# A change to a kernel

A Trainium2 kernel in raw Bass. Each change is traced through the code before it is run; then its result is given, and at the end why.

## The inputs

From the reference program:

~~~python
kernel_name = 'mk_vit_tower_d1_tok_img768_r4_ecd18a'
~~~

The reference program's inputs, by name, type and shape:

~~~text
x: float32 [2, 32, 128, 128]
L0_tok_conv_w: float32 [128, 32, 8, 8]
L0_tok_conv_b: float32 [128]
L0_tok_ln1_g: float32 [2, 128]
L0_tok_ln1_b: float32 [2, 128]
L0_tok_qkv_w: float32 [2, 128, 1536]
L0_tok_out_w: float32 [2, 512, 128]
L0_tok_out_b: float32 [2, 128]
L0_tok_ln2_g: float32 [2, 128]
L0_tok_ln2_b: float32 [2, 128]
L0_tok_ff1_w: float32 [2, 128, 512]
L0_tok_ff1_b: float32 [2, 512]
L0_tok_ff2_w: float32 [2, 512, 128]
L0_tok_ff2_b: float32 [2, 128]
L0_tok_lnf_g: float32 [128]
L0_tok_lnf_b: float32 [128]
L0_tok_head_w: float32 [128, 192]
L0_tok_head_b: float32 [192]
L0_attn_W_qkv: float32 [192, 576]
L0_attn_W_out: float32 [192, 192]
L0_attn_b_out: float32 [192]
L0_ffn_w_fc: float32 [768, 192]
L0_ffn_b_fc: float32 [768]
L0_ffn_w_proj: float32 [192, 768]
L0_ffn_b_proj: float32 [192]
L0_ffn_alpha_e: float32 [3]
L0_ffn_alpha_r: float32 [3]
~~~

## The kernel

This version passes the check below. Parts that the changes do not touch are left out, as marked.

~~~python
from contextlib import ExitStack
import numpy as np
import concourse.bass as bass
from concourse import mybir
F32 = mybir.dt.float32
F32R = mybir.dt.float32r
ALU = mybir.AluOpType
ACT = mybir.ActivationFunctionType
AX_X = mybir.AxisListType.X
P = 128
IMAGES, LAYERS = 2, 2
CHANNELS, SIDE, PATCH = 32, 128, 8
TOKENS = (SIDE // PATCH) ** 2
TILES = TOKENS // P
D = 128
# ... lines 16 to 19 left out
FF = 512
# ... lines 21 to 23 left out
ECH = E // EC
# ... lines 25 to 28 left out
HMAX = 768
# ... lines 30 to 32 left out
SEG = 48
HSEG, ESEG = HMAX // SEG, E // SEG
# ... lines 35 to 41 stand in the diff
ROW, _at = {}, 0
for _name, _n in (("out_b", LAYERS * D), ("ff2_b", LAYERS * D), ("head_b", E), ("b_out", E), ("b_proj", E)):
    ROW[_name] = _at
    _at += _n
NROW = _at
# ... lines 47 to 53 stand in the diff
            return ctx.enter_context(nc.sbuf_tensor(name, shape, dt))
        def sem(name):
            return ctx.enter_context(nc.semaphore(name))
        def per_image(name, shape, dt=F32):
            return [sb(f"{name}{i}", shape, dt) for i in range(IMAGES)]
# ... lines 59 to 63 left out
        def col(name, n=0):
            at = P + KVW + COL[name][0] + n
# ... lines 66 to 71 stand in the diff
        qkw_parts = [parts(f"qkw{l}", [P, 2 * INNER]) for l in range(LAYERS)]
        ff1w_parts = [parts(f"ff1w{l}", [P, FF]) for l in range(LAYERS)]
        aqkvw = sb("aqkvw", [P, ECH, 3 * E])
        fcw = sb("fcw", [P, ECH, HMAX])
        aqkvw_parts = parts("aqkvw", [P, ECH, 3 * E])
        fcw_parts = parts("fcw", [P, ECH, HMAX])
# ... lines 78 to 98 left out
        def ff1w(l):
            return restw[l][:, PAIRS * D:PAIRS * D + FF]
# ... lines 101 to 103 left out
        def bias_row(name, n=0, width=D):
            at = ROW[name] + n * width
            return rows_sb[:, at:at + width]
# ... lines 107 to 110 left out
        stats = per_image("stats", [P, TILES, 9])
        stats3 = per_image("stats3", [P, TILES, 9])
        mv = per_image("mv", [P, TILES, 2])
        rstd = per_image("rstd", [P, TILES])
# ... lines 115 to 121 stand in the diff
        ksum = per_image("ksum", [P, PAIRS])
        rksum = per_image("rksum", [P, PAIRS])
        nqmax = per_image("nqmax", [P, TILES, HEADS])
        qsum = per_image("qsum", [P, TILES, HEADS])
# ... lines 126 to 155 left out
        bank = [ctx.enter_context(nc.psum_tensor(f"bank{i}", [P, 512], F32)) for i in range(8)]
        HROW_BANK = bank[6]
# ... lines 158 to 170 stand in the diff
        CW_BANK = [bank[2], bank[6], bank[3], bank[3]]
        TURNF_BANK = [bank[6], bank[4]]
        HEAD_BANK = [bank[2], bank[7]]
        TURN3_BANK = [bank[2], bank[0]]
# ... lines 175 to 181 left out
        AT3_BANK = [bank[5], bank[1]]
        ATT3_BANK = [bank[2], bank[7]]
        QK3_BANK = [(bank[5], bank[1]), (bank[3], bank[7])]
        PROJ3_BANK = [(bank[0], bank[3]), (bank[4], bank[5])]
# ... lines 186 to 192 stand in the diff
        centred3, centred_last, coefficients_ready, context3_done, context3_ready, context_block_ready_act = (
            sem(n) for n in ("centred3", "centred_last", "coefficients_ready", "context3_done", "context3_ready", "context_block_ready_act",))
        context_block_ready_dve, context_done, context_out_done, context_scaled_ready, conv_done, denominator3_ready = (
# ... lines 196 to 203 stand in the diff
            sem(n) for n in ("head_in_ready", "high3", "high4", "inverse3_ready", "k_done", "k_exp_ready",))
        k_inverse_ready, k_max_ready, k_tokens_act, k_tokens_dve, k_turned, key_weight_high = (
            sem(n) for n in ("k_inverse_ready", "k_max_ready", "k_tokens_act", "k_tokens_dve", "k_turned", "key_weight_high",))
        key_weight_low0, keys_of_y_done, keys_of_y_ready_act, keys_of_y_ready_dve, last_turned, low3 = (
            sem(n) for n in ("key_weight_low0", "keys_of_y_done", "keys_of_y_ready_act", "keys_of_y_ready_dve", "last_turned", "low3",))
        low4, mean1_ready, mean2_ready, mean3_ready, mean4_ready, mean_last_ready = (
            sem(n) for n in ("low4", "mean1_ready", "mean2_ready", "mean3_ready", "mean4_ready", "mean_last_ready",))
        moments1_done, moments2_done, moments3_done, moments4_done, moments_done, moments_last_done = (
            sem(n) for n in ("moments1_done", "moments2_done", "moments3_done", "moments4_done", "moments_done", "moments_last_done",))
        normalised2, normalised4, numerators3_done, out3_done, out_ready, phi3_exp_ready = (
            sem(n) for n in ("normalised2", "normalised4", "numerators3_done", "out3_done", "out_ready", "phi3_exp_ready",))
        phi3_plus_one_ready, phi3_ready, proj3_done, proj_masks_ready, q3_columns, q3_turned = (
            sem(n) for n in ("phi3_plus_one_ready", "phi3_ready", "proj3_done", "proj_masks_ready", "q3_columns", "q3_turned",))
        q_columns_act, q_done, q_exp_ready, q_inverse_ready, q_max_ready, q_normalised = (
            sem(n) for n in ("q_columns_act", "q_done", "q_exp_ready", "q_inverse_ready", "q_max_ready", "q_normalised",))
        q_shifted, q_sum_ready, q_turned, qk3_done, query_weight_high, rest_high3 = (
            sem(n) for n in ("q_shifted", "q_sum_ready", "q_turned", "qk3_done", "query_weight_high", "rest_high3",))
        rest_high4, turned3, turned4, v3_done, v3_ready, x_and_ff2_bias = (
# ... lines 222 to 227 stand in the diff
        stored = sem("stored")
        block = ctx.enter_context(nc.Block())
        @block.sync
        def _(sp):
            def load(dst, src, name):
                sp.dma_start(dst, src).then_inc(loaded[name], 16)
# ... lines 234 to 256 left out
            load(qkvw[0][:, 2 * INNER:], qkv_w[0][:, 2 * INNER:], "v0")
            load(aoutw[:], aout_w, "aout")
            load(restw[1][:], rest_w[1], "rest1")
            load(qkvw[1][:], qkv_w[1], "qkv1")
# ... lines 261 to 266 stand in the diff
            sp.wait_ge(out_ready, 3)
            store(1, 0)
# ... lines 269 to 272 left out
        def _(pe):
# ... lines 274 to 340 left out
            def attend(s, t, half):
                for c in (2 * half, 2 * half + 1):
                    mm = nc.tensor.matmul(ATT_BANK[s][t][:, 0:D], qT[:, t, c * P:(c + 1) * P], cw[:, c, :],
                                          start=(c == 0), stop=(c == PAIRS - 1))
                return mm
            def ff1_high(s, c):
                l, i = divmod(s, IMAGES)
                for part in range(2):
                    mm = nc.tensor.matmul(FF1_BANK[s][c // 2][:, (c % 2) * TOKENS:(c % 2 + 1) * TOKENS],
                                          ff1w_parts[l][part][:, c * P:(c + 1) * P], yT_hi[i][:],
                                          start=(part == 0), stop=False)
                return mm
# ... lines 353 to 481 left out
            pe.wait_ge(loaded["patches1b"], 16)
# ... lines 483 to 509 left out
            pe.wait_ge(loaded["v0"], 16)
# ... lines 511 to 527 left out
            pe.wait_ge(loaded["rest0"], 16)
# ... lines 529 to 538 left out
            attend(0, 0, 0).then_inc(attention_done, 1)
# ... lines 540 to 542 left out
            attend(0, 0, 1).then_inc(attention_done, 1)
            pe.wait_ge(k_tokens_act, 2)
            keys_of_y(1, 1).then_inc(keys_of_y_done, 1)
            pe.wait_ge(q_columns_act, 1)
            pe.wait_ge(q_shifted, 4)
            attend(0, 1, 0).then_inc(attention_done, 1)
            attend(0, 1, 1).then_inc(attention_done, 1)
# ... lines 550 to 560 left out
            pe.wait_ge(normalised2, 2)
# ... lines 562 to 580 stand in the diff
            pe.wait_ge(gelu_ready, 1)
            ff2(0, 0).then_inc(ff2_done, 1)
            ff1_low(0, 3).then_inc(ff1_done, 1)
            pe.wait_ge(gelu_ready, 2)
            ff2(0, 1).then_inc(ff2_done, 1)
            pe.wait_ge(normalised2, 4)
            turn(TURN2_BANK[1], xn[1]).then_inc(xn_turned, 1)
            pe.wait_ge(gelu_ready, 3)
# ... lines 589 to 595 stand in the diff
            ff1_high(1, 1)
            ff1_low(1, 1).then_inc(ff1_done, 1)
            ff1_high(1, 2)
            ff1_low(1, 2).then_inc(ff1_done, 1)
            ff1_high(1, 3)
            ff1_low(1, 3).then_inc(ff1_done, 1)
            pe.wait_ge(gelu_ready, 5)
            ff2(1, 0).then_inc(ff2_done, 1)
            pe.wait_ge(gelu_ready, 6)
            ff2(1, 1).then_inc(ff2_done, 1)
# ... lines 606 to 608 left out
            ff2(1, 2).then_inc(ff2_done, 1)
            pe.wait_ge(gelu_ready, 8)
            ff2(1, 3).then_inc(ff2_done, 1)
# ... lines 612 to 674 left out
            attend(2, 0, 0).then_inc(attention_done, 1)
            pe.wait_ge(context_scaled_ready, 12)
            attend(2, 0, 1).then_inc(attention_done, 1)
            pe.wait_ge(keys_of_y_ready_dve, 4)
            context(3, 0).then_inc(context_done, 1)
            pe.wait_ge(x_mid, 5)
            pe.wait_ge(q_columns_act, 3)
            attend(2, 1, 0).then_inc(attention_done, 1)
            attend(2, 1, 1).then_inc(attention_done, 1)
# ... lines 684 to 690 left out
            pe.wait_ge(loaded["head"], 16)
# ... lines 692 to 694 left out
            pe.wait_ge(normalised2, 6)
            turn(TURN2_BANK[2], xn[0]).then_inc(xn_turned, 1)
            pe.wait_ge(context_scaled_ready, 14)
            attend(3, 0, 0).then_inc(attention_done, 1)
            pe.wait_ge(context_scaled_ready, 16)
            attend(3, 0, 1).then_inc(attention_done, 1)
            pe.wait_ge(q_columns_act, 4)
            attend(3, 1, 0).then_inc(attention_done, 1)
            attend(3, 1, 1).then_inc(attention_done, 1)
            pe.wait_ge(ff_in_high, 3)
            ff1_high(2, 0)
            pe.wait_ge(ff_in_low, 3)
# ... lines 707 to 713 stand in the diff
            ff1_low(2, 3).then_inc(ff1_done, 1)
            pe.wait_ge(gelu_ready, 9)
            ff2(2, 0).then_inc(ff2_done, 1)
            pe.wait_ge(gelu_ready, 10)
            ff2(2, 1).then_inc(ff2_done, 1)
            pe.wait_ge(normalised2, 8)
            turn(TURN2_BANK[3], xn[1]).then_inc(xn_turned, 1)
            pe.wait_ge(gelu_ready, 11)
            ff2(2, 2).then_inc(ff2_done, 1)
            pe.wait_ge(gelu_ready, 12)
            ff2(2, 3).then_inc(ff2_done, 1)
            pe.wait_ge(ff_in_high, 4)
            ff1_high(3, 0)
            pe.wait_ge(ff_in_low, 4)
            ff1_low(3, 0).then_inc(ff1_done, 1)
            ff1_high(3, 1)
            ff1_high(3, 2)
            ff1_low(3, 1).then_inc(ff1_done, 1)
            pe.wait_ge(centred_last, 2)
            turn(TURNF_BANK[0], xn[0]).then_inc(last_turned, 1)
            ff1_low(3, 2).then_inc(ff1_done, 1)
# ... lines 735 to 738 left out
            ff1_low(3, 3).then_inc(ff1_done, 1)
            pe.wait_ge(gelu_ready, 14)
            ff2(3, 0).then_inc(ff2_done, 1)
            ff2(3, 1).then_inc(ff2_done, 1)
            pe.wait_ge(gelu_ready, 15)
            ff2(3, 2).then_inc(ff2_done, 1)
            pe.wait_ge(gelu_ready, 16)
            ff2(3, 3).then_inc(ff2_done, 1)
            pe.wait_ge(centred3, 2)
            turn3(TURN3_BANK[0], TURN3_REST_BANK[0], xn[0]).then_inc(turned3, 1)
# ... lines 749 to 754 left out
            turn(TURNF_BANK[1], xn[1]).then_inc(last_turned, 1)
# ... lines 756 to 767 left out
            turn3(TURN3_BANK[1], TURN3_REST_BANK[1], xn[1]).then_inc(turned3, 1)
# ... lines 769 to 779 left out
            pe.wait_ge(loaded["aout"], 16)
# ... lines 781 to 790 left out
            turn3(TURN4_BANK[0], TURN4_REST_BANK[0], xn[0]).then_inc(turned4, 1)
# ... lines 792 to 818 left out
            turn3(TURN4_BANK[1], TURN4_REST_BANK[1], xn[1]).then_inc(turned4, 1)
# ... lines 820 to 852 left out
        def _(dve):
# ... lines 854 to 867 left out
            def normalise(i, t, src, width):
                return nc.vector.tensor_scalar(xn[i][:, t, 0:width], src[i][:, t, 0:width], mv[i][:, t, 0:1],
                                               rstd[i][:, t:t + 1], ALU.subtract, ALU.mult)
            def centre(i, t, src, width):
                return nc.vector.tensor_scalar(xn[i][:, t, 0:width], src[i][:, t, 0:width], mv[i][:, t, 0:1], None,
                                               ALU.subtract)
            def widen_offset():
                return nc.vector.tensor_scalar(lnf_b_wide, ones[:, 0:P], col("lnf_b"), None, ALU.mult)
            def head_row_ready():
# ... lines 877 to 886 stand in the diff
            def k_max(s, b):
# ... lines 888 to 906 left out
            def evict(dst, src):
                return nc.vector.tensor_copy(dst, src)
# ... lines 909 to 1000 left out
            low_part(yT_lo[0][:], TURN1_BANK[0][:, 0:TOKENS], yT_hi[0][:]).then_inc(y_low, 1)
# ... lines 1002 to 1010 left out
            dve.wait_ge(loaded["mix"], 16)
# ... lines 1012 to 1044 left out
            low_part(yT_lo[1][:], TURN1_BANK[1][:, 0:TOKENS], yT_hi[1][:]).then_inc(y_low, 1)
# ... lines 1046 to 1075 left out
            add_attention(0, 0).then_inc(x_mid, 1)
            dve.wait_ge(attention_done, 4)
            add_attention(0, 1).then_inc(x_mid, 1)
            dve.wait_ge(x_mid, 1)
            moments(0, 0, x[0][:, 0, :]).then_inc(moments2_done, 1)
            dve.wait_ge(x_mid, 2)
            moments(0, 1, x[0][:, 1, :]).then_inc(moments2_done, 1)
            dve.wait_ge(moments2_done, 1)
# ... lines 1084 to 1099 stand in the diff
            moments(1, 0, x[1][:, 0, :]).then_inc(moments2_done, 1)
            dve.wait_ge(attention_done, 8)
            add_attention(1, 1).then_inc(x_mid, 1)
            dve.wait_ge(moments2_done, 3)
            mean_and_variance(1, 0, stats).then_inc(mean2_ready, 1)
            dve.wait_ge(x_mid, 4)
# ... lines 1106 to 1116 stand in the diff
            add_ff(0, 1).then_inc(x_new, 1)
            dve.wait_ge(x_new, 1)
            moments(0, 0, x[0][:, 0, :]).then_inc(moments1_done, 1)
            dve.wait_ge(x_new, 2)
# ... lines 1121 to 1134 left out
            low_part(yT_lo[0][:], TURN1_BANK[2][:, 0:TOKENS], yT_hi[0][:]).then_inc(y_low, 1)
            dve.wait_ge(ff2_done, 8)
            dve.wait_ge(x_and_ff2_bias, 2)
            add_ff(1, 0).then_inc(x_new, 1)
            add_ff(1, 1).then_inc(x_new, 1)
            dve.wait_ge(x_new, 3)
            moments(1, 0, x[1][:, 0, :]).then_inc(moments1_done, 1)
            dve.wait_ge(x_new, 4)
# ... lines 1143 to 1162 left out
            low_part(yT_lo[1][:], TURN1_BANK[3][:, 0:TOKENS], yT_hi[1][:]).then_inc(y_low, 1)
# ... lines 1164 to 1202 left out
            dve.wait_ge(attention_done, 10)
            add_attention(2, 0).then_inc(x_mid, 1)
            dve.wait_ge(x_mid, 5)
# ... lines 1206 to 1210 left out
            mean_and_variance(0, 0, stats).then_inc(mean2_ready, 1)
            dve.wait_ge(q_sum_ready, 8)
            q_inverse_sum(3, 1).then_inc(q_inverse_ready, 1)
            dve.wait_ge(attention_done, 12)
            add_attention(2, 1).then_inc(x_mid, 1)
            dve.wait_ge(context_done, 8)
            context_block(3).then_inc(context_block_ready_dve, 1)
            dve.wait_ge(x_mid, 6)
# ... lines 1219 to 1232 stand in the diff
            moments(1, 0, x[1][:, 0, :]).then_inc(moments2_done, 1)
            head_row_ready()
            dve.wait_ge(attention_done, 16)
            add_attention(3, 1).then_inc(x_mid, 1)
            dve.wait_ge(moments2_done, 7)
            mean_and_variance(1, 0, stats).then_inc(mean2_ready, 1)
            dve.wait_ge(x_mid, 8)
# ... lines 1240 to 1250 stand in the diff
            dve.wait_ge(x_new, 5)
            moments(0, 0, x[0][:, 0, :]).then_inc(moments_last_done, 1)
            dve.wait_ge(x_new, 6)
# ... lines 1254 to 1278 left out
            dve.wait_ge(ff2_done, 16)
            dve.wait_ge(x_and_ff2_bias, 4)
            add_ff(3, 0).then_inc(x_new, 1)
            add_ff(3, 1).then_inc(x_new, 1)
            dve.wait_ge(x_new, 7)
            moments(1, 0, x[1][:, 0, :]).then_inc(moments_last_done, 1)
            dve.wait_ge(x_new, 8)
# ... lines 1286 to 1349 left out
            normalise(0, 0, h, E).then_inc(normalised4, 1)
            normalise(0, 1, h, E).then_inc(normalised4, 1)
# ... lines 1352 to 1379 left out
            normalise(1, 0, h, E).then_inc(normalised4, 1)
            normalise(1, 1, h, E).then_inc(normalised4, 1)
# ... lines 1382 to 1396 left out
            add_ff3(1, 1).then_inc(out_ready, 1)
        @block.scalar
# ... lines 1399 to 1408 stand in the diff
                                            ACT.Exp, bias=nkmax[i][:, c:c + 1], accum_out=ksum[i][:, c:c + 1])
            def q_exp(s, t):
# ... lines 1411 to 1414 left out
            def context_scaled(s, c):
                return nc.scalar.activation(cw[:, c, :], CW_BANK[s][:, c * D:(c + 1) * D], ACT.Copy,
                                            scale=rksum[s % IMAGES][:, c:c + 1])
# ... lines 1418 to 1426 left out
            def phi3_exp(i, t):
                return nc.scalar.activation(qk3e[i][:, t, :], QK3_BANK[i][t][:, 0:2 * E], ACT.Exp,
                                            scale=rstd[i][:, t:t + 1])
            def phi3_plus_one(i, t):
                return nc.scalar.activation(qk3p[i][:, t, :], QK3_BANK[i][t][:, 0:2 * E], ACT.Identity,
                                            bias=ones[:, 0:1], scale=rstd[i][:, t:t + 1])
# ... lines 1433 to 1443 left out
            act.wait_ge(loaded["qkv0k"], 16)
            evict(qkw_parts[0][0][:, INNER:2 * INNER], qkvw[0][:, INNER:2 * INNER]).then_inc(key_weight_high, 1)
            act.wait_ge(loaded["qkv0q"], 16)
            evict(qkw_parts[0][0][:, 0:INNER], qkvw[0][:, 0:INNER]).then_inc(query_weight_high, 1)
            act.wait_ge(y_turned, 1)
            evict(yT_hi[0][:], TURN1_BANK[0][:, 0:TOKENS]).then_inc(y_high, 1)
            act.wait_ge(loaded["aqkv"], 16)
# ... lines 1451 to 1469 left out
            evict(yT_hi[1][:], TURN1_BANK[1][:, 0:TOKENS]).then_inc(y_high, 1)
            act.wait_ge(keys_of_y_ready_dve, 1)
            evict(ykey[:, 256:512], YK_BANK[0][:, 256:512]).then_inc(keys_of_y_ready_act, 1)
            act.wait_ge(loaded["qkv1"], 16)
# ... lines 1474 to 1487 left out
            act.wait_ge(q_shifted, 3)
            q_exp(1, 0).then_inc(q_exp_ready, 1)
# ... lines 1490 to 1496 stand in the diff
            act.wait_ge(q_shifted, 4)
            q_exp(1, 1).then_inc(q_exp_ready, 1)
            act.wait_ge(keys_of_y_ready_dve, 2)
            evict(ykey[:, 256:512], YK_BANK[1][:, 256:512]).then_inc(keys_of_y_ready_act, 1)
            act.wait_ge(loaded["rest1"], 16)
            evict(ff1w_parts[1][0][:], ff1w(1))
            act.wait_ge(context_done, 4)
            context_block(1).then_inc(context_block_ready_act, 1)
            act.wait_ge(k_inverse_ready, 2)
# ... lines 1506 to 1525 stand in the diff
            act.wait_ge(ff1_done, 8)
# ... lines 1527 to 1529 left out
            evict(yT_hi[0][:], TURN1_BANK[2][:, 0:TOKENS]).then_inc(y_high, 1)
# ... lines 1531 to 1534 left out
            evict(yT_hi[1][:], TURN1_BANK[3][:, 0:TOKENS]).then_inc(y_high, 1)
# ... lines 1536 to 1552 left out
            act.wait_ge(keys_of_y_ready_dve, 3)
# ... lines 1554 to 1559 stand in the diff
            act.wait_ge(q_shifted, 7)
# ... lines 1561 to 1564 left out
            evict(qT[:, 1, :], QT_BANK[2][1][:]).then_inc(q_columns_act, 1)
            act.wait_ge(q_shifted, 8)
# ... lines 1567 to 1572 stand in the diff
            act.wait_ge(context_out_done, 4)
            context_scaled(3, 0).then_inc(context_scaled_ready, 1)
            context_scaled(3, 1).then_inc(context_scaled_ready, 1)
            context_scaled(3, 2).then_inc(context_scaled_ready, 1)
# ... lines 1577 to 1594 stand in the diff
            gelu(3, 1).then_inc(gelu_ready, 1)
            act.wait_ge(ff1_done, 16)
# ... lines 1597 to 1655 left out
        def _(pool):
            def inverse_deviation(i):
                return nc.gpsimd.tensor_tensor(rstd[i][:], mv[i][:, :, 1], minus_half[:], ALU.pow)
            def low_part(lo, exact, hi):
                return nc.gpsimd.tensor_tensor(lo, exact, hi.bitcast(F32), ALU.subtract)
# ... lines 1661 to 1663 left out
            def add_row(i, row):
                return nc.gpsimd.tensor_tensor(xb[i][:], x[i][:], row.unsqueeze(1).to_broadcast([P, TILES, D]),
                                               ALU.add)
# ... lines 1667 to 1677 left out
            def mix_fc(c):
                view = fcw[:, c, :].rearrange("p (s n) -> p s n", n=SEG)
                return nc.gpsimd.tensor_tensor(view, view, fc_mix[:, c, :].unsqueeze(2).to_broadcast([P, HSEG, SEG]),
                                               ALU.mult)
# ... lines 1682 to 1697 left out
            pool.wait_ge(loaded["rows"], 32)
            pool.wait_ge(y_ready, 4)
            add_row(0, bias_row("out_b", 0))
            pool.wait_ge(q_inverse_ready, 2)
            normalise_q(0, 1).then_inc(q_normalised, 1)
            pool.wait_ge(query_weight_high, 2)
# ... lines 1704 to 1712 stand in the diff
            normalise_q(1, 1).then_inc(q_normalised, 1)
# ... lines 1714 to 1735 stand in the diff
            normalise_q(2, 0).then_inc(q_normalised, 1)
            add_row(0, bias_row("out_b", 1))
            pool.wait_ge(q_inverse_ready, 6)
            normalise_q(2, 1).then_inc(q_normalised, 1)
# ... lines 1740 to 1761 stand in the diff
            add_row3(0, bias_row("b_out", 0, E))
            pool.wait_ge(mean_last_ready, 4)
# ... lines 1764 to 1770 stand in the diff
            pool.wait_ge(normalised4, 2)
# ... lines 1772 to 1780 left out
def kernel(**inputs):
# ... lines 1782 to 1784 left out
    T = "L0_tok_"
# ... lines 1786 to 1788 left out
    convT = a[T + "conv_w"].reshape(D, KCONV * P).T
# ... lines 1790 to 1796 stand in the diff
    headmask[:EC, :EC] = np.kron(np.eye(HG, dtype=np.float32), np.ones((D3, D3), np.float32))
# ... lines 1798 to 1803 stand in the diff
                           a["L0_attn_b_out"], a["L0_ffn_b_proj"]])[None]
    rest = [np.concatenate([_chunks(a[T + "out_w"][l], P).reshape(P, -1), a[T + "ff1_w"][l],
                            _chunks(a[T + "ff2_w"][l], P).reshape(P, -1)], axis=1) for l in range(LAYERS)]
    mask_h = np.array([[u < r * e for u in range(HMAX)] for e in EMBED for r in RATIO], np.float32)
    mask_e = np.array([[u < e for u in range(E)] for e in EMBED for r in RATIO], np.float32)
# ... lines 1809 to 1815 stand in the diff
        "head_w": a[T + "head_w"], "aqkv_w": _rows192(a["L0_attn_W_qkv"]),
# ... lines 1817 to 1822 left out
    build(nc, out=out, **args)
# ... lines 1824 to 1826 left out
~~~

## The check

Each version is built for the chip and then run in the instruction-level simulator with its race detector on. The run must end, and the outputs must be finite and agree with the reference within bounds. A version can fail by a data race, a semaphore race, a deadlock, NaN or inf, wrong values, a read of memory that it has not written, or a refusal by the build. The simulator fills memory that was never written with NaN and refuses most reads of bytes that still belong to an earlier tile.

## Change 1, to the kernel above

~~~diff
--- before.py
+++ after.py
@@ -35,7 +35,7 @@
 EPS_LN, EPS_Z = 1e-5, 1e-6
 STEPS = IMAGES * LAYERS
 COL = {}
-for _name, _n in (("conv_b", 1), ("ln1_g", LAYERS), ("ln1_b", LAYERS), ("ln2_g", LAYERS), ("ln2_b", LAYERS),
+for _name, _n in (("conv_b", 1), ("ln1_g", LAYERS), ("ln1_b", LAYERS),
                   ("ff1_b", LAYERS * FC), ("lnf_g", 1), ("lnf_b", 1), ("b_fc", HC)):
     COL[_name] = (sum(n for _, n in COL.values()), _n)
 NCOL = sum(n for _, n in COL.values())
@@ -47,7 +47,7 @@
 GROW = 2 * D
 CONV_AT = (0, 1, 4, 8, 12, KCONV)
 CONV_PIECES = len(CONV_AT) - 1
-def build(nc, small, convb, norm_rows0, norm_rows1, embed0, patches1, qkv_w, rest_w, rows, mix, fc_w, proj_w,
+def build(nc, small, convb, norm_rows0, norm_rows1, ff_norm_rows0, ff_norm_rows1, embed0, patches1, qkv_w, rest_w, rows, mix, fc_w, proj_w,
           head_w, aqkv_w, aout_w, out):
     with ExitStack() as ctx:
         def sb(name, shape, dt=F32):
@@ -66,6 +66,7 @@
             return small_sb[:, at:at + 1]
         convb_sb = sb("convb_sb", [P, D])
         norm_rows_sb = [sb(f"norm_rows_sb{l}", [P, GROW]) for l in range(LAYERS)]
+        ff_norm_rows_sb = [sb(f"ff_norm_rows_sb{l}", [P, GROW]) for l in range(LAYERS)]
         embed_sb = sb("embed_sb", [P, KCONV, D + TOKENS])
         patches1_sb = sb("patches1_sb", [P, KCONV, TOKENS])
         qkvw = [sb(f"qkvw{l}", [P, 3 * INNER]) for l in range(LAYERS)]
@@ -115,7 +116,7 @@
         xg = per_image("xg", [P, TILES, D])
         y = per_image("y", [P, TILES, D])
         xn = per_image("xn", [P, TILES, E])
-        yT = per_image("yT", [P, TOKENS])
+        yT = [y[i][:].rearrange("p t n -> p (t n)") for i in range(IMAGES)]
         yT_hi, yT_lo = (per_image(f"yT_{part}", [P, TOKENS], F32R) for part in ("hi", "lo"))
         yT3_hi, yT3_lo, yT3_rest = (per_image(f"yT3_{part}", [P, TOKENS], F32R) for part in ("hi", "lo", "rest"))
         nkmax = per_image("nkmax", [P, PAIRS])
@@ -158,13 +159,13 @@
         CONV_BANK = [(bank[1], bank[5]), (bank[3], bank[6])]
         MIX_BANK = [bank[7], bank[0]]
         TURN1_BANK = [bank[4], bank[2], bank[3], bank[2]]
-        TURN2_BANK = [bank[4], bank[6], bank[7], bank[4]]
+        TURN2_BANK = [bank[2], bank[6], bank[7], bank[4]]
         Q_BANK = [(bank[7], bank[1]), (bank[4], bank[3]), (bank[5], bank[1]), (bank[6], bank[2])]
         K_BANK = [(bank[5], bank[4]), (bank[6], bank[1]), (bank[3], bank[0]), (bank[3], bank[5])]
         KT_BANK = [(bank[2], bank[1]), (bank[0], bank[6]), (bank[4], bank[7]), (bank[5], bank[1])]
         QT_BANK = [(bank[5], bank[7]), (bank[0], bank[5]), (bank[3], bank[0]), (bank[7], bank[0])]
         ATT_BANK = [(bank[4], bank[3]), (bank[3], bank[7]), (bank[2], bank[2]), (bank[5], bank[2])]
-        FF1_BANK = [(bank[4], bank[7]), (bank[0], bank[5]), (bank[4], bank[2]), (bank[5], bank[3])]
+        FF1_BANK = [(bank[4], bank[1]), (bank[7], bank[5]), (bank[4], bank[3]), (bank[5], bank[3])]
         FF2_BANK = [(bank[3], bank[0]), (bank[6], bank[4]), (bank[0], bank[7]), (bank[5], bank[4])]
         YK_BANK = [bank[4], bank[1], bank[4], bank[4]]
         CTX_BANK = [bank[7], bank[2], bank[0], bank[6]]
@@ -186,7 +187,7 @@
         FC3_BANK = [(bank[3], bank[2], bank[6]), (bank[5], bank[0], bank[0])]
         loaded = {n: sem(f"loaded_{n}") for n in (
             "aout", "aqkv", "cb", "embed0", "embed1", "embed2", "embed3", "embed4", "fc", "head",
-            "mix", "patches1a", "patches1b", "proj", "qkv0k", "qkv0q", "qkv1", "rest0", "rest1",
+            "ff_norm0", "ff_norm1", "mix", "patches1a", "patches1b", "proj", "qkv0k", "qkv0q", "qkv1", "rest0", "rest1",
             "rg", "rows", "small", "v0")}
         aqkv_weight_high, attention3_columns, attention3_ready, attention3_turned, attention_done, centred1 = (
             sem(n) for n in ("aqkv_weight_high", "attention3_columns", "attention3_ready", "attention3_turned", "attention_done", "centred1",))
@@ -196,8 +197,8 @@
             sem(n) for n in ("context_block_ready_dve", "context_done", "context_out_done", "context_scaled_ready", "conv_done", "denominator3_ready",))
         deviation1_ready, deviation2_ready, deviation3_ready, deviation4_ready, deviation_last_ready, fc3_done = (
             sem(n) for n in ("deviation1_ready", "deviation2_ready", "deviation3_ready", "deviation4_ready", "deviation_last_ready", "fc3_done",))
-        ff1_done, ff1_weight_low, ff2_done, ff_in_high, ff_in_low, ff_in_ready = (
-            sem(n) for n in ("ff1_done", "ff1_weight_low", "ff2_done", "ff_in_high", "ff_in_low", "ff_in_ready",))
+        ff1_done, ff1_weight_low, ff2_done, ff_in_high, ff_in_low, fc_mixed = (
+            sem(n) for n in ("ff1_done", "ff1_weight_low", "ff2_done", "ff_in_high", "ff_in_low", "fc_mixed",))
         gelu3_ready, gelu_ready, h_and_proj_bias, h_mid, h_ready, head_done = (
             sem(n) for n in ("gelu3_ready", "gelu_ready", "h_and_proj_bias", "h_mid", "h_ready", "head_done",))
         head_in_ready, high3, high4, inverse3_ready, k_done, k_exp_ready = (
@@ -222,6 +223,7 @@
             sem(n) for n in ("rest_high4", "turned3", "turned4", "v3_done", "v3_ready", "x_and_ff2_bias",))
         x_mid, x_new, x_ready, xn_turned, y_high, y_low = (
             sem(n) for n in ("x_mid", "x_new", "x_ready", "xn_turned", "y_high", "y_low",))
+        centred2, fc_weight_high, ff1_weight_high = sem("centred2"), sem("fc_weight_high"), sem("ff1_weight_high")
         y_ready, y_turned = (
             sem(n) for n in ("y_ready", "y_turned",))
         consts_set = sem("consts_set")
@@ -261,6 +263,8 @@
             load(projw[:], proj_w, "proj")
             load(fcw[:], fc_w, "fc")
             load(restw[0][:], rest_w[0], "rest0")
+            load(ff_norm_rows_sb[0][:], ff_norm_rows0.to_broadcast([P, GROW]), "ff_norm0")
+            load(ff_norm_rows_sb[1][:], ff_norm_rows1.to_broadcast([P, GROW]), "ff_norm1")
             sp.wait_ge(out_ready, 2)
             store(0, 1)
             store(0, 0)
@@ -562,19 +566,18 @@
             turn(TURN2_BANK[0], xn[0]).then_inc(xn_turned, 1)
             pe.wait_ge(context_scaled_ready, 6)
             attend(1, 0, 0).then_inc(attention_done, 1)
+            pe.wait_ge(ff_in_high, 1)
+            pe.wait_ge(ff1_weight_low, 1)
+            ff1_high(0, 0)
             pe.wait_ge(context_scaled_ready, 8)
             attend(1, 0, 1).then_inc(attention_done, 1)
-            pe.wait_ge(q_columns_act, 2)
-            attend(1, 1, 0).then_inc(attention_done, 1)
-            attend(1, 1, 1).then_inc(attention_done, 1)
-            pe.wait_ge(ff_in_ready, 1)
-            pe.wait_ge(ff1_weight_low, 1)
-            ff1_high(0, 0)
             pe.wait_ge(ff_in_low, 1)
             ff1_low(0, 0).then_inc(ff1_done, 1)
             ff1_high(0, 1)
             ff1_low(0, 1).then_inc(ff1_done, 1)
-            pe.wait_ge(x_mid, 4)
+            pe.wait_ge(q_columns_act, 2)
+            attend(1, 1, 0).then_inc(attention_done, 1)
+            attend(1, 1, 1).then_inc(attention_done, 1)
             ff1_high(0, 2)
             ff1_low(0, 2).then_inc(ff1_done, 1)
             ff1_high(0, 3)
@@ -589,7 +592,7 @@
             ff2(0, 2).then_inc(ff2_done, 1)
             pe.wait_ge(gelu_ready, 4)
             ff2(0, 3).then_inc(ff2_done, 1)
-            pe.wait_ge(x_new, 2)
+            pe.wait_ge(ff_in_high, 2)
             ff1_high(1, 0)
             pe.wait_ge(ff_in_low, 2)
             ff1_low(1, 0).then_inc(ff1_done, 1)
@@ -707,7 +710,6 @@
             ff1_low(2, 0).then_inc(ff1_done, 1)
             ff1_high(2, 1)
             ff1_low(2, 1).then_inc(ff1_done, 1)
-            pe.wait_ge(x_mid, 8)
             ff1_high(2, 2)
             ff1_low(2, 2).then_inc(ff1_done, 1)
             ff1_high(2, 3)
@@ -877,10 +879,18 @@
                 return nc.vector.tensor_tensor(head_row[:], HROW_BANK[:, 0:E], bias_row("head_b", 0, E), ALU.add)
             def low_part(lo, exact, hi):
                 return nc.vector.tensor_tensor(lo, exact, hi.bitcast(F32), ALU.subtract)
-            def affine_high_part(s):
+            def ff_centre_and_gain(s, t):
                 l, i = divmod(s, IMAGES)
-                return nc.vector.tensor_scalar(yT_hi[i][:], TURN2_BANK[s][:, 0:TOKENS], col("ln2_g", l),
-                                               col("ln2_b", l), ALU.mult, ALU.add)
+                return nc.vector.scalar_tensor_tensor(out=xg[i][:, t, :], in0=x[i][:, t, :], scalar=mv[i][:, t, 0:1],
+                                                      in1=ff_norm_rows_sb[l][:, 0:D], op0=ALU.subtract, op1=ALU.mult)
+            def ff_scale_and_offset(s, t):
+                l, i = divmod(s, IMAGES)
+                return nc.vector.scalar_tensor_tensor(out=xn[i][:, t, 0:D], in0=xg[i][:, t, :],
+                                                      scalar=rstd[i][:, t:t + 1],
+                                                      in1=ff_norm_rows_sb[l][:, D:2 * D], op0=ALU.mult, op1=ALU.add)
+            def ff_low_part(s):
+                i = s % IMAGES
+                return low_part(yT_lo[i][:], TURN2_BANK[s][:, 0:TOKENS], yT_hi[i][:])
             def qk_low_part(l, half):
                 at = slice(half * INNER, (half + 1) * INNER)
                 return low_part(qkw_parts[l][1][:, at], qkvw[l][:, at], qkw_parts[l][0][:, at])
@@ -1084,16 +1094,23 @@
             mean_and_variance(0, 0, stats).then_inc(mean2_ready, 1)
             dve.wait_ge(moments2_done, 2)
             mean_and_variance(0, 1, stats).then_inc(mean2_ready, 1)
+            dve.wait_ge(loaded["ff_norm0"], 16)
+            dve.wait_ge(mean2_ready, 1)
+            ff_centre_and_gain(0, 0).then_inc(centred2, 1)
+            dve.wait_ge(mean2_ready, 2)
+            ff_centre_and_gain(0, 1).then_inc(centred2, 1)
             dve.wait_ge(context_done, 4)
             context_block(1).then_inc(context_block_ready_dve, 1)
             dve.wait_ge(q_turned, 3)
             evict(qT[:, 0, :], QT_BANK[1][0][:])
             k_inverse_sum(1).then_inc(k_inverse_ready, 1)
             dve.wait_ge(deviation2_ready, 1)
-            normalise(0, 0, x, D).then_inc(normalised2, 1)
-            normalise(0, 1, x, D).then_inc(normalised2, 1)
-            dve.wait_ge(xn_turned, 1)
-            affine_high_part(0).then_inc(ff_in_high, 1)
+            dve.wait_ge(centred2, 1)
+            ff_scale_and_offset(0, 0).then_inc(normalised2, 1)
+            dve.wait_ge(centred2, 2)
+            ff_scale_and_offset(0, 1).then_inc(normalised2, 1)
+            dve.wait_ge(ff_in_high, 1)
+            ff_low_part(0).then_inc(ff_in_low, 1)
             dve.wait_ge(attention_done, 6)
             add_attention(1, 0).then_inc(x_mid, 1)
             dve.wait_ge(x_mid, 3)
@@ -1106,11 +1123,17 @@
             moments(1, 1, x[1][:, 1, :]).then_inc(moments2_done, 1)
             dve.wait_ge(moments2_done, 4)
             mean_and_variance(1, 1, stats).then_inc(mean2_ready, 1)
+            dve.wait_ge(mean2_ready, 3)
+            ff_centre_and_gain(1, 0).then_inc(centred2, 1)
+            dve.wait_ge(mean2_ready, 4)
+            ff_centre_and_gain(1, 1).then_inc(centred2, 1)
             dve.wait_ge(deviation2_ready, 2)
-            normalise(1, 0, x, D).then_inc(normalised2, 1)
-            normalise(1, 1, x, D).then_inc(normalised2, 1)
-            dve.wait_ge(xn_turned, 2)
-            affine_high_part(1).then_inc(ff_in_high, 1)
+            dve.wait_ge(centred2, 3)
+            ff_scale_and_offset(1, 0).then_inc(normalised2, 1)
+            dve.wait_ge(centred2, 4)
+            ff_scale_and_offset(1, 1).then_inc(normalised2, 1)
+            dve.wait_ge(ff_in_high, 2)
+            ff_low_part(1).then_inc(ff_in_low, 1)
             dve.wait_ge(ff2_done, 4)
             dve.wait_ge(x_and_ff2_bias, 1)
             add_ff(0, 0).then_inc(x_new, 1)
@@ -1219,14 +1242,21 @@
             moments(0, 1, x[0][:, 1, :]).then_inc(moments2_done, 1)
             dve.wait_ge(moments2_done, 6)
             mean_and_variance(0, 1, stats).then_inc(mean2_ready, 1)
+            dve.wait_ge(loaded["ff_norm1"], 16)
+            dve.wait_ge(mean2_ready, 5)
+            ff_centre_and_gain(2, 0).then_inc(centred2, 1)
+            dve.wait_ge(mean2_ready, 6)
+            ff_centre_and_gain(2, 1).then_inc(centred2, 1)
             k_inverse_sum(3).then_inc(k_inverse_ready, 1)
             dve.wait_ge(q_turned, 7)
             evict(qT[:, 0, :], QT_BANK[3][0][:])
             dve.wait_ge(deviation2_ready, 3)
-            normalise(0, 0, x, D).then_inc(normalised2, 1)
-            normalise(0, 1, x, D).then_inc(normalised2, 1)
-            dve.wait_ge(xn_turned, 3)
-            affine_high_part(2).then_inc(ff_in_high, 1)
+            dve.wait_ge(centred2, 5)
+            ff_scale_and_offset(2, 0).then_inc(normalised2, 1)
+            dve.wait_ge(centred2, 6)
+            ff_scale_and_offset(2, 1).then_inc(normalised2, 1)
+            dve.wait_ge(ff_in_high, 3)
+            ff_low_part(2).then_inc(ff_in_low, 1)
             dve.wait_ge(attention_done, 14)
             add_attention(3, 0).then_inc(x_mid, 1)
             dve.wait_ge(x_mid, 7)
@@ -1240,11 +1270,17 @@
             moments(1, 1, x[1][:, 1, :]).then_inc(moments2_done, 1)
             dve.wait_ge(moments2_done, 8)
             mean_and_variance(1, 1, stats).then_inc(mean2_ready, 1)
+            dve.wait_ge(mean2_ready, 7)
+            ff_centre_and_gain(3, 0).then_inc(centred2, 1)
+            dve.wait_ge(mean2_ready, 8)
+            ff_centre_and_gain(3, 1).then_inc(centred2, 1)
             dve.wait_ge(deviation2_ready, 4)
-            normalise(1, 0, x, D).then_inc(normalised2, 1)
-            normalise(1, 1, x, D).then_inc(normalised2, 1)
-            dve.wait_ge(xn_turned, 4)
-            affine_high_part(3).then_inc(ff_in_high, 1)
+            dve.wait_ge(centred2, 7)
+            ff_scale_and_offset(3, 0).then_inc(normalised2, 1)
+            dve.wait_ge(centred2, 8)
+            ff_scale_and_offset(3, 1).then_inc(normalised2, 1)
+            dve.wait_ge(ff_in_high, 4)
+            ff_low_part(3).then_inc(ff_in_low, 1)
             dve.wait_ge(ff2_done, 12)
             add_ff(2, 0).then_inc(x_new, 1)
             add_ff(2, 1).then_inc(x_new, 1)
@@ -1399,10 +1435,8 @@
         def _(act):
             def evict(dst, src):
                 return nc.scalar.activation(dst, src, ACT.Copy)
-            def affine(i, bankof, g, b):
-                return nc.scalar.activation(yT[i][:], bankof[:, 0:TOKENS], ACT.Identity, bias=b, scale=g)
             def gain(i, bankof):
-                return nc.scalar.activation(yT[i][:], bankof[:, 0:TOKENS], ACT.Copy, scale=col("lnf_g"))
+                return nc.scalar.activation(yT[i], bankof[:, 0:TOKENS], ACT.Copy, scale=col("lnf_g"))
             def k_exp(s, c):
                 i = s % IMAGES
                 return nc.scalar.activation(kexp[:, c, :], K_BANK[s][c // 2][:, (c % 2) * TOKENS:(c % 2 + 1) * TOKENS],
@@ -1490,7 +1524,7 @@
             context_scaled(0, 1).then_inc(context_scaled_ready, 1)
             context_scaled(0, 2).then_inc(context_scaled_ready, 1)
             context_scaled(0, 3).then_inc(context_scaled_ready, 1)
-            evict(ff1w_parts[0][0][:], ff1w(0))
+            evict(ff1w_parts[0][0][:], ff1w(0)).then_inc(ff1_weight_high, 1)
             act.wait_ge(k_turned, 8)
             evict(ktok[:, 1, :], KT_BANK[1][1][:]).then_inc(k_tokens_act, 1)
             evict(qT[:, 1, :], QT_BANK[0][1][:]).then_inc(q_columns_act, 1)
@@ -1506,20 +1540,20 @@
             act.wait_ge(context_out_done, 2)
             context_scaled(1, 0).then_inc(context_scaled_ready, 1)
             context_scaled(1, 1).then_inc(context_scaled_ready, 1)
+            act.wait_ge(xn_turned, 1)
+            evict(yT_hi[0][:], TURN2_BANK[0][:, 0:TOKENS]).then_inc(ff_in_high, 1)
             context_scaled(1, 2).then_inc(context_scaled_ready, 1)
             context_scaled(1, 3).then_inc(context_scaled_ready, 1)
             act.wait_ge(q_turned, 4)
             evict(qT[:, 1, :], QT_BANK[1][1][:]).then_inc(q_columns_act, 1)
-            act.wait_ge(ff_in_high, 1)
-            affine(0, TURN2_BANK[0], col("ln2_g", 0), col("ln2_b", 0)).then_inc(ff_in_ready, 1)
             act.wait_ge(ff1_done, 2)
             gelu(0, 0).then_inc(gelu_ready, 1)
             gelu(0, 1).then_inc(gelu_ready, 1)
             act.wait_ge(ff1_done, 4)
             gelu(0, 2).then_inc(gelu_ready, 1)
             gelu(0, 3).then_inc(gelu_ready, 1)
-            act.wait_ge(ff_in_high, 2)
-            affine(1, TURN2_BANK[1], col("ln2_g", 0), col("ln2_b", 0)).then_inc(ff_in_ready, 1)
+            act.wait_ge(xn_turned, 2)
+            evict(yT_hi[1][:], TURN2_BANK[1][:, 0:TOKENS]).then_inc(ff_in_high, 1)
             act.wait_ge(ff1_done, 6)
             gelu(1, 0).then_inc(gelu_ready, 1)
             gelu(1, 1).then_inc(gelu_ready, 1)
@@ -1554,6 +1588,8 @@
             evict(ykey[:, 256:512], YK_BANK[2][:, 256:512]).then_inc(keys_of_y_ready_act, 1)
             act.wait_ge(context_done, 6)
             context_block(2).then_inc(context_block_ready_act, 1)
+            act.wait_ge(fc_mixed, 2)
+            evict(fcw_parts[0][:, 0, :], fcw[:, 0, :]).then_inc(fc_weight_high, 1)
             act.wait_ge(context_out_done, 3)
             context_scaled(2, 0).then_inc(context_scaled_ready, 1)
             context_scaled(2, 1).then_inc(context_scaled_ready, 1)
@@ -1567,6 +1603,7 @@
             q_exp(3, 1).then_inc(q_exp_ready, 1)
             act.wait_ge(keys_of_y_ready_dve, 4)
             evict(ykey[:, 256:512], YK_BANK[3][:, 256:512]).then_inc(keys_of_y_ready_act, 1)
+            evict(fcw_parts[0][:, 1, :], fcw[:, 1, :]).then_inc(fc_weight_high, 1)
             act.wait_ge(context_done, 8)
             context_block(3).then_inc(context_block_ready_act, 1)
             act.wait_ge(k_inverse_ready, 4)
@@ -1577,18 +1614,16 @@
             context_scaled(3, 3).then_inc(context_scaled_ready, 1)
             act.wait_ge(q_turned, 8)
             evict(qT[:, 1, :], QT_BANK[3][1][:]).then_inc(q_columns_act, 1)
-            act.wait_ge(ff_in_high, 3)
-            affine(0, TURN2_BANK[2], col("ln2_g", 1), col("ln2_b", 1)).then_inc(ff_in_ready, 1)
-            evict(fcw_parts[0][:, 0, :], fcw[:, 0, :])
-            evict(fcw_parts[0][:, 1, :], fcw[:, 1, :])
+            act.wait_ge(xn_turned, 3)
+            evict(yT_hi[0][:], TURN2_BANK[2][:, 0:TOKENS]).then_inc(ff_in_high, 1)
             act.wait_ge(ff1_done, 10)
             gelu(2, 0).then_inc(gelu_ready, 1)
             gelu(2, 1).then_inc(gelu_ready, 1)
             act.wait_ge(ff1_done, 12)
             gelu(2, 2).then_inc(gelu_ready, 1)
             gelu(2, 3).then_inc(gelu_ready, 1)
-            act.wait_ge(ff_in_high, 4)
-            affine(1, TURN2_BANK[3], col("ln2_g", 1), col("ln2_b", 1)).then_inc(ff_in_ready, 1)
+            act.wait_ge(xn_turned, 4)
+            evict(yT_hi[1][:], TURN2_BANK[3][:, 0:TOKENS]).then_inc(ff_in_high, 1)
             act.wait_ge(last_turned, 1)
             gain(0, TURNF_BANK[0]).then_inc(head_in_ready, 1)
             gelu(3, 0).then_inc(gelu_ready, 1)
@@ -1704,9 +1739,9 @@
             qk_low_part(1, 0)
             qk_low_part(1, 1)
             low_part(aqkvw_parts[1][:, 0, :], aqkvw[:, 0, :], aqkvw_parts[0][:, 0, :])
-            pool.wait_ge(loaded["fc"], 16)
-            mix_fc(0)
             add_row(1, bias_row("out_b", 0))
+            pool.wait_ge(ff1_weight_high, 1)
+            low_part(ff1w_parts[0][1][:], ff1w(0), ff1w_parts[0][0][:]).then_inc(ff1_weight_low, 1)
             pool.wait_ge(q_inverse_ready, 3)
             normalise_q(1, 0).then_inc(q_normalised, 1)
             pool.wait_ge(q_inverse_ready, 4)
@@ -1714,22 +1749,19 @@
             pool.wait_ge(mean2_ready, 2)
             inverse_deviation(0).then_inc(deviation2_ready, 1)
             pool.wait_ge(normalised2, 2)
-            low_part(ff1w_parts[0][1][:], ff1w(0), ff1w_parts[0][0][:]).then_inc(ff1_weight_low, 1)
-            pool.wait_ge(ff_in_ready, 1)
-            low_part(yT_lo[0][:], yT[0][:], yT_hi[0][:]).then_inc(ff_in_low, 1)
             add_row(0, bias_row("ff2_b", 0)).then_inc(x_and_ff2_bias, 1)
             pool.wait_ge(mean2_ready, 4)
             inverse_deviation(1).then_inc(deviation2_ready, 1)
             pool.wait_ge(normalised2, 4)
             add_row(1, bias_row("ff2_b", 0)).then_inc(x_and_ff2_bias, 1)
-            pool.wait_ge(ff_in_ready, 2)
-            low_part(yT_lo[1][:], yT[1][:], yT_hi[1][:]).then_inc(ff_in_low, 1)
             pool.wait_ge(mean1_ready, 6)
             inverse_deviation(0).then_inc(deviation1_ready, 1)
             pool.wait_ge(mean1_ready, 8)
             inverse_deviation(1).then_inc(deviation1_ready, 1)
+            pool.wait_ge(loaded["fc"], 16)
             pool.wait_ge(y_ready, 8)
-            mix_fc(1)
+            mix_fc(0).then_inc(fc_mixed, 1)
+            mix_fc(1).then_inc(fc_mixed, 1)
             pool.wait_ge(loaded["proj"], 16)
             mix_proj()
             pool.wait_ge(q_inverse_ready, 5)
@@ -1740,22 +1772,23 @@
             low_part(ff1w_parts[1][1][:], ff1w(1), ff1w_parts[1][0][:]).then_inc(ff1_weight_low, 1)
             mix_biases()
             add_row(1, bias_row("out_b", 1))
+            pool.wait_ge(fc_weight_high, 1)
+            low_part(fcw_parts[1][:, 0, :], fcw[:, 0, :], fcw_parts[0][:, 0, :])
             pool.wait_ge(q_inverse_ready, 7)
             normalise_q(3, 0).then_inc(q_normalised, 1)
             pool.wait_ge(q_inverse_ready, 8)
             normalise_q(3, 1).then_inc(q_normalised, 1)
             pool.wait_ge(mean2_ready, 6)
             inverse_deviation(0).then_inc(deviation2_ready, 1)
-            pool.wait_ge(ff_in_ready, 3)
-            low_part(yT_lo[0][:], yT[0][:], yT_hi[0][:]).then_inc(ff_in_low, 1)
+            pool.wait_ge(normalised2, 6)
             add_row(0, bias_row("ff2_b", 1)).then_inc(x_and_ff2_bias, 1)
             pool.wait_ge(mean2_ready, 8)
             inverse_deviation(1).then_inc(deviation2_ready, 1)
-            pool.wait_ge(ff_in_ready, 4)
-            low_part(yT_lo[1][:], yT[1][:], yT_hi[1][:]).then_inc(ff_in_low, 1)
+            pool.wait_ge(normalised2, 8)
+            add_row(1, bias_row("ff2_b", 1)).then_inc(x_and_ff2_bias, 1)
             pool.wait_ge(mean_last_ready, 2)
             inverse_deviation(0).then_inc(deviation_last_ready, 1)
-            add_row(1, bias_row("ff2_b", 1)).then_inc(x_and_ff2_bias, 1)
+            pool.wait_ge(fc_weight_high, 2)
             low_part(fcw_parts[1][0:EB, 1, :], fcw[0:EB, 1, :], fcw_parts[0][0:EB, 1, :])
             pool.wait_ge(mean3_ready, 2)
             inverse_deviation(0).then_inc(deviation3_ready, 1)
@@ -1764,7 +1797,6 @@
             inverse_deviation(1).then_inc(deviation_last_ready, 1)
             pool.wait_ge(mean3_ready, 4)
             inverse_deviation(1).then_inc(deviation3_ready, 1)
-            low_part(fcw_parts[1][:, 0, :], fcw[:, 0, :], fcw_parts[0][:, 0, :])
             add_row3(1, bias_row("b_out", 0, E))
             pool.wait_ge(mean4_ready, 2)
             inverse_deviation(0).then_inc(deviation4_ready, 1)
@@ -1790,7 +1822,7 @@
     embed0 = _chunks(np.concatenate([convT, xt[0]], axis=1), P)
     patches1 = _chunks(xt[1], P)
     cols = [a[T + "conv_b"][None]]
-    cols += [a[T + n] for n in ("ln1_g", "ln1_b", "ln2_g", "ln2_b")]
+    cols += [a[T + n] for n in ("ln1_g", "ln1_b")]
     cols += [a[T + "ff1_b"].reshape(LAYERS * FC, P), a[T + "lnf_g"][None], a[T + "lnf_b"][None],
              a["L0_ffn_b_fc"].reshape(HC, P)]
     headmask = np.zeros((P, KVW), np.float32)
@@ -1798,6 +1830,7 @@
     headmask[:EC, EC:] = np.kron(np.eye(HG, dtype=np.float32), np.ones((D3, 1), np.float32))
     small = np.concatenate([np.eye(P, dtype=np.float32), headmask, np.concatenate(cols).T], axis=1)
     norm_rows = [np.concatenate([a[T + "ln1_g"][l], a[T + "ln1_b"][l]])[None] for l in range(LAYERS)]
+    ff_norm_rows = [np.concatenate([a[T + "ln2_g"][l], a[T + "ln2_b"][l]])[None] for l in range(LAYERS)]
     convb = np.zeros((P, D), np.float32)
     convb[0] = a[T + "conv_b"]
     rows = np.concatenate([a[T + "out_b"].reshape(-1), a[T + "ff2_b"].reshape(-1), a[T + "head_b"],
@@ -1809,7 +1842,8 @@
     alpha_e = np.repeat(a["L0_ffn_alpha_e"], len(RATIO))[:, None]
     alpha_r = np.tile(a["L0_ffn_alpha_r"], len(EMBED))[:, None]
     host = {
-        "small": small, "convb": convb, "norm_rows0": norm_rows[0], "norm_rows1": norm_rows[1], "embed0": embed0, "patches1": patches1,
+        "small": small, "convb": convb, "norm_rows0": norm_rows[0], "norm_rows1": norm_rows[1],
+        "ff_norm_rows0": ff_norm_rows[0], "ff_norm_rows1": ff_norm_rows[1], "embed0": embed0, "patches1": patches1,
         "qkv_w": a[T + "qkv_w"], "rest_w": np.stack(rest), "rows": rows,
         "mix": np.concatenate([mask_h, mask_e, mask_e[:, EA:], mask_h[:, ::SEG], mask_e[:, ::SEG], alpha_e, alpha_r], axis=1),
         "fc_w": _rows192(a["L0_ffn_w_fc"].T), "proj_w": _chunks(a["L0_ffn_w_proj"].T, P),
~~~

### Trace

1. The diff, hunk by hunk.
 - `COL` drops `ln2_g`/`ln2_b`. `build` gains `ff_norm_rows0/1`, with two `[P, GROW]` buffers.
 - `yT` becomes a view of `y`.
 - `TURN2_BANK[0]` goes 4 to 2, `FF1_BANK[0]` to (1st 4, 2nd 1), `FF1_BANK[1]` to (7, 5), and `FF1_BANK[2]` to (4, 3).
 - Semaphores: `ff_in_ready` goes; `fc_mixed`, `centred2`, `fc_weight_high`, `ff1_weight_high`, `ff_norm0/1` come.
 - SP gains two loads.
 - PE: `ff1_high(0, 0)` and the next ff1 calls move among the `attend(1, ...)` calls; the waits `x_mid` 4, `x_new` 2 and `x_mid` 8 go.
 - DVE: `normalise` and `affine_high_part` become `ff_centre_and_gain`, `ff_scale_and_offset`, `ff_low_part`.
 - ACT: `affine` goes, evicts into `yT_hi` come, and the fcw evicts move.
 - Pool: low parts, `mix_fc` and `add_row` move.
 - Host: `cols` shrinks and the `ff_norm_rows` arrays are added.

2. Host and columns. `cols` and `COL` both lose the same 2*LAYERS entries at the same place, so later offsets agree. Each `ff_norm_rows` array has one row of 2*D = 256, which is `GROW`. The gain sits in 0:D and the offset in D:2*D, matching the two operands. The affine is now applied per token before the turn, with features on the free axis, so the arithmetic is equivalent.

3. Who writes `ff_norm_rows_sb` before it is read? SP loads both before its output waits. DVE waits `loaded["ff_norm0"], 16` before step 0 and `ff_norm1` before step 2; steps 1 and 3 follow on the same queue. Closed.

4. Can the `yT` view of `y` be clobbered? `gain(0, ...)` writes it after `last_turned` 1, when the PE has passed all four TURN1 turns. MATMULs complete in program order, as the Trainium skill's page on TensorE states. The view has 2*128 = 256 columns, which is `TOKENS`. The printed readers of the old contents are gone.

5. DVE chain. Do read-after-write pairs have waits? `mv` is read after `mean2_ready` 1 and 2, `xg` after `centred2` 1 and 2, and `rstd` after `deviation2_ready` 1. Steps 1 to 3 use 3/4, 5/6 and 7/8 in the same way. Every count matches its increments. `xn[0]` is rewritten in step 2 after `ff_in_high` 1, which ACT gives only after `xn_turned` 1. That closes the write-after-read.

6. `yT_hi[0]` is written by ACT after `xn_turned` 1. The PE has then completed earlier reads. `yT_lo[0]` is written after `ff_in_high` 1, so it inherits this order. `ff1_high` waits `ff_in_high` 1, `ff1_low` waits `ff_in_low` 1.

7. Pool weights. The ff1w low part waits `ff1_weight_high` 1, and the PE waits `ff1_weight_low` 1. `mix_fc(0)` and `mix_fc(1)` raise `fc_mixed` to 2 before the first fcw evict, and `fc_weight_high` 1 and 2 gate the low parts. Could this cycle? Pool reaches `fc_mixed` needing only `mean1_ready` 8, `y_ready` 8 and the load. ACT's first fcw evict needs nothing from the Pool instructions behind `fc_weight_high` 1 in the printed lines. No cycle appears.

8. Does `add_ff(2, 0)`, with no `x_and_ff2_bias` wait, still find its row sum? Pool runs `add_row(0, ff2_b 1)`, then `inverse_deviation(1)` raising `deviation2_ready` to 4. DVE waits for 4 first. Each Q7 core does its share in order, and completion needs all eight, so the order holds.

9. PE head of the change, with real values: `context_scaled_ready` 6, `attend(1, 0, 0)`, `ff_in_high` 1, `ff1_high(0, 0)` into bank 4, then `attend(1, 0, 1)`. ACT evicts `yT_hi[0]` after `context_scaled(1, 1)`, which is value 6, and then makes 7 and 8. There is no deadlock. The open attention group is in bank 3 and ff1 is in bank 4, so no `first_mm` clears the other's bits.

10. Bank 2 for `TURN2_BANK[0]`: does a reader of `CTX_BANK[1]` = bank 2 remain? `context_scaled_ready` 6 needs `context_out_done` 2, and no context-out call stands between the turn and that wait, so it is issued before. Its own waits on both context blocks are in left-out lines. DVE's block precedes `normalised2` 2. No printed line shows a fault.

11. Removed `x_new` 2. It guarded old `FF1_BANK[1][0]` = bank 0 against `add_ff(0, 1)`. The new bank is 7, read by `add_attention(1, 1)`, which precedes `x_mid` 4 and `normalised2` 4, and the PE waits `normalised2` 4. Closed.

12. Removed `x_mid` 8. Step 2 now puts chunks 2 and 3 in bank 3, while `ATT_BANK[3]` is (5, 2). `FF2_BANK[2]` is (0, 7), also clear of it. Bank 5 for ff1 of step 3 comes after `ff_in_high` 4, behind `x_mid` 8. Closed.

13. Removed `x_mid` 4. ff1 chunks 2 and 3 of step 0 moved from bank 7 to bank 1, so that write no longer meets `ATT_BANK[1][1]`. Did the same wait protect anything else? `ATT_BANK[1]` = (3, 7) and `FF2_BANK[0]` = (3, 0). `attend(1, 0, 1)` finishes bank 3 and raises `attention_done` to 6. DVE then runs `add_attention(1, 0)`, the reader of bank 3, and raises `x_mid` to 3. On the PE, `ff2(0, 0)` begins the step 0 group in banks 3 and 0.

14. Is there any path from that DVE read to `ff2(0, 0)`? PE waits after `attend(1, 0, 1)` are `ff_in_low` 1, `q_columns_act` 2 and `gelu_ready` 1. `ff_in_low` 1 comes from `ff_low_part(0)`, which stands before `wait_ge(attention_done, 6)` and `add_attention(1, 0)`. `q_columns_act` 2 needs `q_turned` 4 on ACT. `gelu_ready` 1 needs `ff1_done` 2, a PE count. None passes through `x_mid` 3. The first later PE wait that does is `normalised2` 4, after `ff2(0, 1)`. The bodies of `ff2` and `add_attention` are left out, but the tables named for them give bank 3 to both.

15. Effect: a VectorE read of bank 3 and a TensorE write of the same bank and partitions have no order. The Trainium skill's PSUM page says such an overlap raises a collision and must be semaphore-guarded by bank. Timing may usually leave a gap, since ff1 and gelu lie between, but no semaphore makes it certain.

16. Weighing: values, counts and loads close, and no deadlock shows. The unordered pair `add_attention(1, 0)` against `ff2(0, 0)` on bank 3 is the one fault met, and a race detector should report it. The forecast is a data race.

Verdict before the run: it fails with a data race (chance of passing: 12 in 100).

### Result

The version failed with a data race.

~~~text
PsumBankConflict: PSUM bank conflict (core 0): PE WRITE(bank3) and the earlier DVE READ(bank3) both use PSUM bank 3, partitions 0-31, and nothing orders them: the earlier instruction is DVE instruction #82 and engine PE is only synchronized with DVE instructions through #81.
Prior Instruction I-967 : DVE TensorTensor wait:S[attention_done]>=6 out=[dt.float32@x1_set:[[256, 128], [1, 128]]] in=[dt.float32@bank3_set:[[512, 128], [1, 128]], dt.float32@xb1_set:[[256, 128], [1, 128]]] op=AluOpType.add  update:S[x_mid]++1
Current Instruction I-348 :  PE Matmult wait:S[gelu_ready]>=1 out=[dt.float32@bank3_set:[[512, 128], [1, 128]]] in=[dt.float32@restw0_set+1024:[[1536, 128], [1, 128]], dt.float32@hid_set:[[1024, 128], [1, 128]]] start_tensor_calc=True stop_tensor_calc=False tile_size=(128, 128) tile_position=(0, 0) 
~~~

## Trying a fix

Steps 13 and 14 found it: DVE I-967, after `attention_done` 6, is `add_attention(1, 0)`; PE I-348, after `gelu_ready` 1, opens `ff2(0, 0)` in bank 3. The removed `x_mid` 4 also guarded this pair. `x_mid` 3 suffices, since tile 1 uses bank 7.

~~~diff
--- before.py
+++ after.py
@@ -582,4 +582,5 @@
             ff1_low(0, 2).then_inc(ff1_done, 1)
             ff1_high(0, 3)
+            pe.wait_ge(x_mid, 3)
             pe.wait_ge(gelu_ready, 1)
             ff2(0, 0).then_inc(ff2_done, 1)
~~~

`x_mid` reaches 3 only when the DVE read of bank 3 has completed, so `ff2(0, 0)` then follows it. That read needs `attention_done` 6 and the instructions up to `ff_low_part(0)`, all fed by earlier PE work, so no cycle forms. In the bank tables, the removed `x_mid` 8 and `x_new` 2 leave no such pair. Left-out lines could still hold a second fault in the moved buffers or banks. Chance of passing: 84 in 100.

The patched version passed the check.

The run confirms that `x_mid` 3 closes the reported pair; the patched version was not run on a chip. The patch cures the fault and keeps the change. The forecast's "all fed by earlier PE work" is false: the DVE queue there also waits `loaded["ff_norm0"]`, which SP's load raises. No cycle follows. The printed tables show no other place to mend.

## Why change 1 failed

Before the change, `pe.wait_ge(x_mid, 4)` stood in the PE queue ahead of `ff2(0, 0)`. The DVE raises `x_mid` in order, so the wait for bank 7 guarded bank 3 as well.

The rule comes from the message and from the Trainium skill's PSUM page: accesses by two engines to one bank and quadrant must be guarded by a semaphore. An overlap on a chip raises a collision and can return wrong data to the reader.

The trace in hindsight. Steps 13 and 14 decided it, and the message confirms both. The doubt about the left-out bodies of `ff2` and `add_attention` is settled: both use bank 3.

Step 7 is false in "needing only `mean1_ready` 8, `y_ready` 8 and the load". The Pool queue also waits there for `ff1_weight_high` 1, `q_inverse_ready` 3 and 4, `mean2_ready` 2 and 4, `normalised2` 2 and 4, and `mean1_ready` 6. None of them waits on the fcw evicts in the printed lines, so its finding stands, and the patched version ran to the end.

Step 10 rested on left-out lines, as it said. Step 4 rested partly on them, since it spoke of "printed readers". The run of the patched version reported no fault at either place. Step 15's "Timing may usually leave a gap" was a guess, and no run shows it.

To carry over. When a change removes a semaphore wait because one PSUM bank assignment moved, list every later access on the waiting engine that the wait also ordered. For each bank and quadrant that both engines still use, find another path from the other engine's last access, read or write.
